# A change to a kernel

A Trainium2 kernel in raw Bass. Each change is traced through the code before it is run; then its result is given, and at the end why.

## The inputs

From the reference program:

~~~python
kernel_name = 'mk_sandwich_d1_jaxref_r8_7b3f67'
_drawn_inputs = setup_inputs
def setup_inputs(seed: int=0):
    np.random.seed(seed)
    _w = jnp.asarray
    def _L0_attn_setup():
        import jax, jax.numpy as jnp
        import numpy as np
        B, S, D, H, HD = (2, 256, 128, 16, 64)
        key = jax.random.key(seed)
        ks = jax.random.split(key, 5)
        sc = 1.0 / np.sqrt(D)
        return {'x': jax.random.normal(ks[0], (B, S, D), jnp.float32), 'Wq': jax.random.normal(ks[1], (D, H, HD), jnp.float32) * sc, 'bq': jnp.zeros((H, HD), jnp.float32), 'Wk': jax.random.normal(ks[2], (D, H, HD), jnp.float32) * sc, 'bk': jnp.zeros((H, HD), jnp.float32), 'Wv': jax.random.normal(ks[3], (D, H, HD), jnp.float32) * sc, 'bv': jnp.zeros((H, HD), jnp.float32), 'Wo': jax.random.normal(ks[4], (H, HD, D), jnp.float32) * (1.0 / np.sqrt(H * HD)), 'bo': jnp.zeros((D,), jnp.float32)}
    _L0_attn_in = _L0_attn_setup()
    def _L0_ffn_setup():
        import jax, jax.numpy as jnp
        import numpy as np
        D_MODEL, D_FF, RANK = (128, 512, 32)
        B, S = (4, 512)
        key = jax.random.key(seed)
        ks = jax.random.split(key, 7)
        return {'x': jax.random.normal(ks[0], (B, S, D_MODEL), dtype=jnp.float32), 'U1': jax.random.normal(ks[1], (D_MODEL, RANK), dtype=jnp.float32) * 0.02, 'V1': jax.random.normal(ks[2], (RANK, D_FF), dtype=jnp.float32) * 0.02, 'b1': jnp.zeros((D_FF,), dtype=jnp.float32), 'U2': jax.random.normal(ks[3], (D_FF, RANK), dtype=jnp.float32) * 0.02, 'V2': jax.random.normal(ks[4], (RANK, D_MODEL), dtype=jnp.float32) * 0.02, 'b2': jnp.zeros((D_MODEL,), dtype=jnp.float32)}
    _L0_ffn_in = _L0_ffn_setup()
    _d = {'L0_attn_x': _L0_attn_in['x'], 'L0_attn_Wq': _L0_attn_in['Wq'], 'L0_attn_bq': _L0_attn_in['bq'], 'L0_attn_Wk': _L0_attn_in['Wk'], 'L0_attn_bk': _L0_attn_in['bk'], 'L0_attn_Wv': _L0_attn_in['Wv'], 'L0_attn_bv': _L0_attn_in['bv'], 'L0_attn_Wo': _L0_attn_in['Wo'], 'L0_attn_bo': _L0_attn_in['bo'], 'L0_ffn_U1': _L0_ffn_in['U1'], 'L0_ffn_V1': _L0_ffn_in['V1'], 'L0_ffn_b1': _L0_ffn_in['b1'], 'L0_ffn_U2': _L0_ffn_in['U2'], 'L0_ffn_V2': _L0_ffn_in['V2'], 'L0_ffn_b2': _L0_ffn_in['b2']}
    _x0 = _d['L0_attn_x']
    _d['L0_attn_x'] = jax.random.normal(jax.random.fold_in(jax.random.key(seed), 1), (2, 2048, 128), dtype=_x0.dtype)
    del _x0
    return _d
def setup_inputs(seed=0):
    import zlib
    import numpy as np
    out = dict(_drawn_inputs(seed))
    spreads = {'L0_attn_bq': (0.0, 0.269),
     'L0_attn_bk': (0.0, 0.8),
     'L0_attn_bv': (0.0, 0.1),
     'L0_attn_bo': (0.0, 0.1),
     'L0_ffn_b1': (0.0, 0.408),
     'L0_ffn_b2': (0.0, 0.1)}
    factors = {'L0_ffn_U1': 8.0, 'L0_ffn_V1': 8.0, 'L0_ffn_U2': 3.36, 'L0_ffn_V2': 2.795}
    for name, (base, spread) in spreads.items():
        noise = np.random.default_rng([zlib.crc32(name.encode()), seed]).standard_normal(out[name].shape)
        drawn = base * np.exp(spread * noise) if base else spread * noise
        out[name] = jnp.asarray(drawn.astype(out[name].dtype))
    for name, factor in factors.items():
        out[name] = (out[name] * factor).astype(out[name].dtype)
    return out
~~~

## The kernel

This version passes the check below. Parts that the changes do not touch are left out, as marked.

~~~python
import concourse.bass as bass
from concourse import mybir
from contextlib import ExitStack
F32 = mybir.dt.float32
F32R = mybir.dt.float32r
ALU = mybir.AluOpType
ACT = mybir.ActivationFunctionType
AX = mybir.AxisListType
P = 128
B, S, D = 2, 2048, 128
H, HD = 16, 64
FF, RANK = 512, 32
EPS = 1e-5
PAIRS = H // 2
T = S // P
CH = 512
NC = S // CH
TC = CH // P
SCALE = float(HD) ** -0.5
UNITS = PAIRS * B
CHUNKS = UNITS * NC
STEPS = CHUNKS * T
DOUBLES = STEPS // 2
PER_CHUNK = T // 2
# ... lines 25 to 30 stand in the diff
V_AT = {(0, 6): (0, 2), (1, 0): (2, 1), (1, 6): (3, 2), (2, 0): (5, 1), (2, 4): (6, 2), (2, 6): (8, 2), (2, 7): (10, 1),
        (3, 0): (11, 1), (3, 4): (12, 1), (3, 6): (13, 2), (3, 7): (15, 1)}
# ... lines 33 to 39 stand in the diff
OWN_V_AT = {(0, 0): (4, 4), (0, 1): (8, 4), (0, 2): (12, 4)}
# ... lines 41 to 58 stand in the diff
    return (u + 1, at[c, d]) if (c, d) in at and u + 1 < UNITS else None
def values_at(u, c, d):
    if u == 0 and (c, d) in OWN_V_AT:
        return 0, *OWN_V_AT[c, d]
# ... lines 63 to 69 stand in the diff
    return [g for g, at in enumerate(stage) if at == n]
def spare_banks():
    out = {}
    def use(*key):
        out[key] = f"r{len(out) % 3}"
    for n in range(DOUBLES):
        G, u, c, d = n // PER_CHUNK, n // (PER_CHUNK * NC), n // PER_CHUNK % NC, n % PER_CHUNK
        if n in LATE_X_AT:
            use("xnT", LATE_X_AT[n])
        for st in (2 * n + LEAD, 2 * n + LEAD + 1):
# ... lines 80 to 84 left out
        if values_at(u, c, d):
            v, t0, nt = values_at(u, c, d)
            use("V", v * T + t0)
        if d == Q_AT and G + 2 < CHUNKS:
            use("Q", G + 2)
        if d == M_AT and G + 1 < CHUNKS:
# ... lines 91 to 132 stand in the diff
    x_v = x.rearrange("b (t p) d -> p (b t) d", p=P)
    out_v = out.rearrange("b (t p) d -> p (b t) d", p=P)
# ... lines 135 to 142 left out
    with ctx:
        def sb(name, shape, dt=F32):
            return ctx.enter_context(nc.sbuf_tensor(name, shape, dt))
        ident = sb("ident", [P, P])
        ones = sb("ones", [P, HD])
# ... lines 148 to 159 left out
        probs = sb("probs", [P, RING, 2, CH])
        total = sb("total", [P, 2, 2, CH])
        denom = sb("denom", [P, 2, CH])
        denom_4 = sb("denom_4", [P, CH // 2])
        denom_col = sb("denom_col", [P, CH // HD])
        o_sb = sb("o_sb", [P, 2, CH])
# ... lines 166 to 177 stand in the diff
        recip_col = sb("recip_col", [P, 2, 2 * TC])
# ... lines 179 to 183 left out
        u1 = sb("u1", [P, SPLIT])
        b1c = sb("b1c", [P, FF // P])
        u2 = sb("u2", [P, FF // P, RANK])
        v2 = sb("v2", [P, D])
        b2r = sb("b2r", [P, D])
# ... lines 189 to 195 stand in the diff
            return ctx.enter_context(nc.psum_tensor(name, shape, F32))
        score_ps = [psum(f"score_ps{n}", [P, 2, CH]) for n in range(2)]
        spare_ps = psum("spare_ps", [P, 3, CH])
        o_ps = psum("o_ps", [P, CH])
        bank = {"s00": score_ps[0][:, 0, :], "s01": score_ps[0][:, 1, :], "s10": score_ps[1][:, 0, :],
# ... lines 201 to 209 left out
        x_in = [s[f"x_in{g}"] for g in range(NG)]
        w_in = [s["w_in0"], s["w_in1"]]
# ... lines 212 to 218 stand in the diff
        out_dma = [f[f"out_dma{j}"] for j in range(4)]
        FFN_W_N = 16 * (3 + 3 + 1 + 1 + FF // P + 1)
        v1_third = v1_split[2 * RANK:SPLIT, :]
        pT = [(k_lo if g < NC else k_hi)[0:SPLIT, 0, g % NC * CH:(g % NC + 1) * CH] for g in range(NG)]
        pT_low = [(k_lo if g < NC else k_hi)[RANK:2 * RANK, 0, g % NC * CH:(g % NC + 1) * CH] for g in range(NG)]
        hT = [v_sb[:, 0].rearrange("p t n -> p (t n)").rearrange("p (f n) -> p f n", f=FF // P),
              xnT[:, 0:S].rearrange("p (f n) -> p f n", f=FF // P)]
# ... lines 226 to 235 stand in the diff
        FIRST_K_BANK = ["s11", "r2"] * 2
        FIRST_Q_BANK = ["r2", "s11"]
# ... lines 238 to 247 left out
        class Pe:
# ... lines 249 to 312 left out
            def max_pair(self, n):
# ... lines 314 to 321 left out
                for h in range(2):
                    last = nc.tensor.matmul(ps[h], q_hi[half(h), G % Q_RING, qt * P:(qt + 1) * P],
# ... lines 324 to 329 left out
            def scores(self, st):
                pe = self.pe
                G, kt, u, b, j = st // T, st % T, st // (T * NC), st // (T * NC) % B, st % 2
# ... lines 333 to 346 left out
                for h in range(2):
                    last = nc.tensor.matmul(score_ps[j][:, h, :], k_lo[half(h), b, keys], q_hi[half(h), G % Q_RING, :],
                                            start=False, stop=True, skip_group_check=True)
                last.then_inc(s["score_ready"], 1)
            def values(self, st):
                pe = self.pe
                G, kt, u, b = st // T, st % T, st // (T * NC), st // (T * NC) % B
                if kt == 0:
                    self.take("o", "o", G)
                if u == 0 and kt % TC == 0:
                    pe.wait_ge(s["v_done"], kt + TC)
                elif st % (T * NC) == 0:
                    pe.wait_ge(s["v_done"], (u + 1) * T)
                pe.wait_ge(s["exp_done"], st + 1)
                for h in range(2):
                    last = nc.tensor.matmul(o_ps[half(h), :], v_sb[:, b, kt, half(h)], probs[:, st % RING, h, :],
                                            start=(kt == 0), stop=(kt == T - 1))
                last.then_inc(s["pv_done"], 1)
            def denominators(self, G):
                self.pe.wait_ge(s["sum_done"], (G + 1) * ADDS)
                self.pe.wait_ge(s["merge_done"], G + 1)
                ps = self.take(SPARE["L", G], "L", G)
                for h in range(2):
                    for k in range(2):
                        at = (2 * h + k) * 32
                        last = nc.tensor.matmul(ps[at:at + 32, 0:CH // 2], ones[:, 0:32],
# ... lines 373 to 385 stand in the diff
                ps = [self.take(SPARE[f"Wo{h}", G], "Wo", G) for h in range(2)]
                for t in range(TC):
                    for h in range(2):
                        last = nc.tensor.matmul(ps[h][:, t * D:(t + 1) * D], o_sb[half(h), G % 2, t * P:(t + 1) * P],
                                                w_o[half(h), G // (B * NC) % 2, :], start=True, stop=True)
                last.then_inc(s["wo_ps_ready"], 1)
            def out_projection(self, G):
                self.pe.wait_ge(s["o_norm_done"], G + 1)
                ps = self.take(SPARE["Wo", G], "Wo", G)
                for t in range(TC):
                    for k in range(2):
                        at0 = t * P + k * HD
                        last = nc.tensor.matmul(ps[half(k), t * D:(t + 1) * D], o_sb[:, G % 2, at0:at0 + HD],
                                                w_o[:, G // (B * NC) % 2, :], start=True, stop=True)
                last.then_inc(s["wo_ps_ready"], 1)
            def transpose_x(self, g):
                ps = self.take(FIRST_XT_BANK[g] if g < NC else SPARE["xnT", g], "xnT", g)
                self.pe.wait_ge(s["xn_done"], TC * (g + 1))
                for t in range(TC):
                    last = nc.tensor.transpose(ps[:, t * P:(t + 1) * P], normalised_x(g)[:, t, :], ident[:])
                last.then_inc(s["xnT_ps_ready"], 1)
            def centre(self):
                self.pe.wait_ge(f["ffn_w_in"], FFN_W_N)
                ps = self.take(SPARE["U",], None, 0)
                for k in range(2):
                    last = nc.tensor.matmul(ps[half(k), 0:SPLIT], ones[:], u1[:], start=True, stop=True)
                last.then_inc(f["f_u1_ps"], 1)
                self.user[SPARE["U",]] = "U", 0
            def xn_columns(self, g):
                self.pe.wait_ge(f["f_xn"], g + 1)
                ps = self.take(SPARE["xT", g], "xT", g)
                for t in range(TC):
                    last = nc.tensor.transpose(ps[:, t * P:(t + 1) * P], xn[:, g % 2, t, :], ident[:])
                last.then_inc(f["f_xT_ps"], 1)
            def low_rank(self, g):
                if g == 0:
                    self.pe.wait_ge(f["f_u1"], 1)
                self.pe.wait_ge(f["f_xT"], g + 1)
                ps = self.take(SPARE["p", g], "p", g)
                nc.tensor.matmul(ps[0:SPLIT, :], u1[:], xnT2[:, g % 2, :], start=True, stop=True).then_inc(f["f_p_ps"], 1)
            def hidden(self, g):
                if g == 0:
                    self.pe.wait_ge(f["v1_split"], 2)
                self.pe.wait_ge(f["f_low"], g + 1)
                for k in range(FF // P):
                    ps = self.take(H_BANKS[k], "h", g * (FF // P) + k)
                    nc.tensor.matmul(ps, v1_split[:, k * P:(k + 1) * P], pT[g], start=True, stop=True).then_inc(f["f_h_ps"], 1)
            def second_rank(self, g):
                ps = self.take(SPARE["q", g], "q", g)
                for k in range(FF // P):
                    self.pe.wait_ge(f["f_h"], g * (FF // P) + k + 1)
                    last = nc.tensor.matmul(ps[k * RANK:(k + 1) * RANK, :], u2[:, k, :], hT[g % 2][:, k, :], start=True, stop=True)
                last.then_inc(f["f_q_ps"], 1)
            def outputs(self, g):
                if g == 0:
                    self.pe.wait_ge(f["f_wc"], 2)
                self.pe.wait_ge(f["f_q"], g + 1)
                ps = self.take(SPARE["z", g], "z", g)
                for t in range(TC):
                    last = nc.tensor.matmul(ps[:, t * D:(t + 1) * D], q_parts[:, g % 2, t * P:(t + 1) * P], v2[:], start=True, stop=True)
                last.then_inc(f["f_z_ps"], 1)
        def pe_program(pe):
# ... lines 448 to 473 left out
            for n in range(DOUBLES):
# ... lines 475 to 487 left out
                if d == Q_AT and G + 2 < CHUNKS:
                    me.project_q(G + 2)
                if d == M_AT and G + 1 < CHUNKS:
# ... lines 491 to 498 stand in the diff
                    me.xn_columns(g)
                for g in ffn_at(n, P_AT):
                    me.low_rank(g)
# ... lines 502 to 544 stand in the diff
        def act_k(act, u, c, name=None):
            n = u * NC + c
            ps = bank[name or SPARE["K", n]]
# ... lines 548 to 553 left out
        def act_q(act, G, name=None):
# ... lines 555 to 560 left out
        def act_m(act, G, name=None):
# ... lines 562 to 564 left out
            nc.scalar.activation(max_rows[:, G % 2, :], bank[name or SPARE["M", G]][0:2 * TC, 0:P], ACT.Copy).then_inc(s["m_evac"], 1)
# ... lines 566 to 576 left out
        def act_exp(act, st):
            act.wait_ge(s["score_ready"], st + 1)
            if st >= RING:
                was = st - RING
                G, kt = was // T, was % T
# ... lines 582 to 600 left out
        def act_xn_columns(act, g):
            if g == 0:
                act.wait_ge(f["ffn_w_in"], FFN_W_N)
                nc.scalar.activation(v1_split[:], v1_f32[:], ACT.Copy).then_inc(f["v1_high"], 1)
            act.wait_ge(f["f_xT_ps"], g + 1)
            if g >= 2:
                act.wait_ge(f["f_p_ps"], g - 1)
            nc.scalar.activation(xnT2[:, g % 2, :], bank[SPARE["xT", g]], ACT.Copy).then_inc(f["f_xT"], 1)
        def act_low_rank(act, g):
            act.wait_ge(f["f_p_ps"], g + 1)
            act.wait_ge(s["score_ready"], (UNITS - 1) * NC * T)
            nc.scalar.activation(pT[g], bank[SPARE["p", g]][0:SPLIT, :], ACT.Copy).then_inc(f["f_p"], 1)
        def act_hidden(act, g):
            if g < 2:
                act.wait_ge(s["pv_done"], (UNITS - 1) * NC * T)
            else:
                act.wait_ge(f["f_q_ps"], g - 1)
            for k in range(FF // P):
                act.wait_ge(f["f_h_ps"], g * (FF // P) + k + 1)
                nc.scalar.activation(hT[g % 2][:, k, :], bank[H_BANKS[k]], ACT.Gelu_apprx_tanh, bias=b1c[:, k:k + 1]).then_inc(f["f_h"], 1)
# ... lines 621 to 636 left out
        def act_copy(act, kind, c, name):
            at = 1 if kind == "K" else 0
            nc.scalar.activation(first_f32(kind, c), bank[name], ACT.Identity, bias=b_qk[:, 0, at:at + 1]).then_inc(s["first_copied"], 1)
        def act_program(act):
# ... lines 641 to 659 left out
            for n in range(DOUBLES):
# ... lines 661 to 678 left out
                for g in ffn_at(n, XT):
                    act_xn_columns(act, g)
                for g in ffn_at(n, P_AT):
# ... lines 682 to 712 stand in the diff
                ins = nc.vector.bn_stats(ln_stats[:, slot, t, :], tiles[t])
            ins.then_inc(stats_sem, 1)
            dve.wait_ge(stats_sem, n + 1)
            for t in range(TC):
                ins = nc.vector.bn_aggr(ln_mv[:, slot, t, :], ln_stats[:, slot, t, :])
            ins.then_inc(mv_sem, 1)
        def normalise(dve, tiles, outs, slot, mv_sem, rstd_sem, out_sem, n):
            dve.wait_ge(mv_sem, n + 1)
            dve.wait_ge(rstd_sem, n + 1)
            for t in range(TC):
                nc.vector.tensor_scalar(outs[t], tiles[t], ln_mv[:, slot, t, 0:1], ln_rstd[:, slot, t:t + 1],
                                        ALU.subtract, ALU.mult).then_inc(out_sem, 1)
# ... lines 725 to 729 left out
        def dve_v(dve, u, t0, nt, name=None):
            at = u * T + t0
            dve.wait_ge(s["v_ps"], at + nt)
            if u >= 2 and t0 == 0:
                dve.wait_ge(s["pv_done"], (u - 1) * NC * T)
            nc.vector.tensor_tensor(v_sb[:, u % B, t0:t0 + nt, :],
                                    bank[name or SPARE["V", at]][:, 0:nt * P].rearrange("p (t n) -> p t n", t=nt),
                                    b_v[:, u // B % 2, :].unsqueeze(1).to_broadcast([P, nt, P]), ALU.add).then_inc(s["v_done"], nt)
        def dve_max(dve, n, h):
# ... lines 739 to 742 left out
            nc.vector.reduce_max(max_part[:, G % 2, h, qt, kc:kc + 1], bank[max_bank(n, h)], AX.X).then_inc(s["max_done"], 1)
# ... lines 744 to 751 left out
        def dve_k(dve, u, c, name=None):
# ... lines 753 to 756 left out
            nc.vector.scalar_tensor_tensor(k_lo[:, u % B, cols], ps, b_qk[:, u // B % 2, 1:2],
                                           k_hi[:, u % B, cols].bitcast(F32), ALU.add, ALU.subtract).then_inc(s["k_split"], 1)
        def dve_q(dve, G, name=None):
            ps = bank[name or SPARE["Q", G]]
            dve.wait_ge(s["q_hi_done"], G + 1)
# ... lines 762 to 778 stand in the diff
            nc.vector.reciprocal(denom_col[:], denom_col[:]).then_inc(s["recip_done"], 1)
        def norm(eng, G):
            eng.wait_ge(s["denom_dma"], 32 * (G + 1))
            eng.wait_ge(s["o_copied"], G + 1)
            eng.tensor_tensor(o_sb[:, G % 2], o_sb[:, G % 2], denom[:, G % 2], ALU.mult).then_inc(s["o_norm_done"], 1)
        def dve_y(dve, G):
# ... lines 785 to 787 left out
            so_far = part
            if G < B * NC:
                dve.wait_ge(s["bo_in"], 16)
                dve.wait_ge(s["xn_done"], TC * (g + 1))
                so_far = bo_sb[:].unsqueeze(1).to_broadcast([P, TC, D])
            nc.vector.tensor_tensor(part, bank[SPARE["Wo", G]].rearrange("p (t n) -> p t n", t=TC), so_far, ALU.add).then_inc(s["y_done"], 1)
        def x1_tile(g):
            return y_acc[:, g * TC:(g + 1) * TC, :]
        def rows_of(tile):
            return [tile[:, t, :] for t in range(TC)]
        def dve_st1(dve, g):
            dve.wait_ge(s["y_done"], (PAIRS * B - B + g // NC) * NC + g % NC + 1)
            if g >= 2:
                dve.wait_ge(f["f_rs1"], g - 1)
# ... lines 802 to 807 stand in the diff
            dve.wait_ge(f["f_wst"], 2)
            for k in range(2):
                nc.vector.bn_aggr(w_mv[:, k, :], w_stats[:, k, :]).then_inc(f["f_wmv"], 1)
# ... lines 811 to 818 stand in the diff
            dve.wait_ge(f["f_yn_late"], TC)
            dve.wait_ge(g_in[g % 2], 16 * (g // 2 + 1))
            nc.vector.tensor_tensor(x1_tile(g), x1_tile(g), xg[:, g % 2], ALU.add).then_inc(f["f_x1_late"], 1)
        def dve_st2(dve, g):
            if g < NG - 1:
                dve.wait_ge(f["f_x1"], g + 1)
            else:
                dve.wait_ge(f["f_x1_late"], 1)
            statistics(dve, rows_of(x1_tile(g)), 2 + g % 2, f["f_st2"], f["f_mv2"], g)
        def over_rows(column):
            return column.unsqueeze(2).to_broadcast([P, TC, D])
        def dve_xn(dve, g):
            dve.wait_ge(f["f_rs2"], g + 1)
            if g >= 2:
                dve.wait_ge(f["f_xT_ps"], g - 1)
            nc.vector.tensor_tensor(xn[:, g % 2], x1_tile(g), over_rows(ln_rstd[:, 2 + g % 2, :]), ALU.mult).then_inc(f["f_xn"], 1)
        def dve_low(dve, g):
            if g == 0:
                dve.wait_ge(f["v1_high"], 1)
                nc.vector.tensor_tensor(v1_third, v1_f32[2 * RANK:SPLIT], v1_third.bitcast(F32), ALU.subtract).then_inc(f["v1_split"], 2)
            dve.wait_ge(f["f_p"], g + 1)
            nc.vector.tensor_tensor(pT_low[g], bank[SPARE["p", g]][RANK:2 * RANK, :], pT_low[g].bitcast(F32),
                                    ALU.subtract).then_inc(f["f_low"], 1)
        def dve_z(dve, g):
# ... lines 843 to 868 stand in the diff
                for t in range(TC):
                    part = x1_tile(G // NC % B * NC + G % NC)[:, t, :]
                    ins = nc.vector.scalar_tensor_tensor(part, bank[SPARE[f"Wo{h}", G]][:, t * D:(t + 1) * D],
                                                         recip_col[:, G % 2, h * TC + t:h * TC + t + 1], part, ALU.mult, ALU.add)
                    if h == 0:
                        ins.then_inc(s["y_half"], 1)
            ins.then_inc(s["y_done"], 1)
        def dve_program(dve):
# ... lines 877 to 885 left out
            for n in range(DOUBLES):
                G, u, c, d = n // PER_CHUNK, n // (PER_CHUNK * NC), n // PER_CHUNK % NC, n % PER_CHUNK
                for g in ffn_at(n, LOW):
                    dve_low(dve, g)
                more = 2 * n + LEAD < STEPS
# ... lines 891 to 897 stand in the diff
                    dve_max(dve, 2 * n + LEAD + 1, 1)
                if d == NEG_MAX_AT and G + 1 < CHUNKS:
                    dve_neg_max(dve, G + 1)
                if values_at(u, c, d):
# ... lines 902 to 910 stand in the diff
                if d == Q_AT and G + 2 < CHUNKS:
                    dve_q(dve, G + 2)
                if n + LATE_STATISTICS in LATE_X_AT:
# ... lines 914 to 968 stand in the diff
            pool.wait_ge(added, n + 1)
            nc.gpsimd.tensor_tensor(ln_rstd[:, slot, :], ln_var[:, slot, :], minus_half[:], ALU.pow).then_inc(rstd_ready, 1)
        def pool_r1(pool, g):
# ... lines 972 to 975 left out
            nc.gpsimd.tensor_scalar(ln_var[:, slot, :], ln_mv[:, slot, :, 1], EPS, None, ALU.add).then_inc(f["f_ep1"], 1)
            nc.gpsimd.tensor_scalar(ln_shift[:, slot, :], ln_mv[:, slot, :, 0], -1.0, None, ALU.mult).then_inc(f["f_nm1"], 1)
            pool.wait_ge(f["f_ep1"], g + 1)
            nc.gpsimd.tensor_tensor(ln_rstd[:, slot, :], ln_var[:, slot, :], minus_half[:], ALU.pow).then_inc(f["f_nm1"], 1)
            pool.wait_ge(f["f_nm1"], 2 * (g + 1))
            nc.gpsimd.tensor_tensor(ln_shift[:, slot, :], ln_shift[:, slot, :], ln_rstd[:, slot, :], ALU.mult).then_inc(f["f_rs1"], 1)
        def pool_x1(pool, g):
            pool.wait_ge(f["f_t1"], TC * (g + 1))
            pool.wait_ge(g_in[g % 2], 16 * (g // 2 + 1))
            nc.gpsimd.tensor_tensor(x1_tile(g), x1_tile(g), xg[:, g % 2], ALU.add).then_inc(f["f_x1"], 1)
        def pool_r2(pool, g):
            if g >= 2:
# ... lines 988 to 1003 stand in the diff
            nc.gpsimd.memset(ident[:], 0.0).then_inc(s["ident_ready"], 1)
# ... lines 1005 to 1007 left out
            nc.gpsimd.memset(ones[:], 1.0).then_inc(s["const_ready"], 1)
            nc.gpsimd.memset(neg_max[:], 0.0).then_inc(s["const_ready"], 1)
            def first_rstd(g):
# ... lines 1011 to 1014 left out
                nc.gpsimd.tensor_scalar(ln_var[:, slot, :], ln_mv[:, slot, :, 1], EPS, None, ALU.add).then_inc(s["eps_added"], 1)
                nc.gpsimd.tensor_scalar(ln_shift[:, slot, :], ln_mv[:, slot, :, 0], -1.0, None, ALU.mult).then_inc(s["minus_mean"], 1)
                pool.wait_ge(s["eps_added"], g + 1)
                nc.gpsimd.tensor_tensor(ln_rstd[:, slot, :], ln_var[:, slot, :], minus_half[:], ALU.pow).then_inc(s["minus_mean"], 1)
                pool.wait_ge(s["minus_mean"], 2 * (g + 1))
                nc.gpsimd.tensor_tensor(ln_shift[:, slot, :], ln_shift[:, slot, :], ln_rstd[:, slot, :], ALU.mult).then_inc(s["rstd_done"], 1)
            for g in range(NC):
                first_rstd(g)
            for kind, c in FIRST_COPIES:
                pool.wait_ge(s["first_copied"], copied(kind, c))
                hi, lo = (k_hi[:, 0, c * CH:(c + 1) * CH], k_lo[:, 0, c * CH:(c + 1) * CH]) if kind == "K" else (q_hi[:, c, :], q_lo[:, c, :])
                nc.gpsimd.tensor_tensor(lo, first_f32(kind, c), hi.bitcast(F32), ALU.subtract).then_inc(s["first_split"], 1)
            for n in range(DOUBLES):
# ... lines 1028 to 1034 stand in the diff
                for g in ffn_at(n, R2):
                    pool_r2(pool, g)
                for st in (2 * n, 2 * n + 1):
# ... lines 1038 to 1051 stand in the diff
                done = (i - 1) * B * NC
                queue.wait_ge(s["k_split"], done - NC)
# ... lines 1054 to 1081 left out
        def sp_ffn_weights(sp):
            thirds = [slice(k * RANK, (k + 1) * RANK) for k in range(3)]
            for k in thirds:
                sp.dma_start(u1[:, k], U1).then_inc(f["ffn_w_in"], 16)
# ... lines 1086 to 1095 left out
        def sp_out(sp, g):
            if g < FIN:
# ... lines 1098 to 1104 stand in the diff
            sp.dma_start(bo_sb[:], bo.partition_broadcast(P)).then_inc(s["bo_in"], 16)
            sp_m(sp, 0)
            for n in range(DOUBLES):
                G, u, c, d = n // PER_CHUNK, n // (PER_CHUNK * NC), n // PER_CHUNK % NC, n % PER_CHUNK
                if u % B == 0 and c == 2 and d == WEIGHTS_AT and u // B + 1 < PAIRS:
# ... lines 1110 to 1118 stand in the diff
                for g in ffn_at(n, ST1):
# ... lines 1120 to 1123 left out
            for j in range(4):
                sp.wait_ge(out_dma[j], 16 * (NG // 4))
# ... lines 1126 to 1158 left out
~~~

## The check

Each version is built for the chip and then run in the instruction-level simulator with its race detector on. The run must end, and the outputs must be finite and agree with the reference within bounds. A version can fail by a data race, a semaphore race, a deadlock, NaN or inf, wrong values, a read of memory that it has not written, or a refusal by the build. The simulator fills memory that was never written with NaN and refuses most reads of bytes that still belong to an earlier tile. The race detector takes semaphore waits and drains, with what follows from them, as order. Queue order serves between TensorE's matmuls and transposes, except in the row-tile case below; on another engine it does not order a compute instruction's write after an earlier compute instruction's read, whatever the distance. It also counts as data races, when nothing orders them, two engines on one PSUM bank and 32-partition quadrant, reads included; two matmuls from different row tiles of one tiling mode into one bank and quadrant; and two Pool instructions in which different Q7 cores both read or both write the same 16 partitions, the cores being counted from each operand's start partition. A wait on an engine's compute instruction covers its earlier compute instructions. Most reads of SBUF or PSUM bytes last written under another tensor's name are refused, padding included.

## Change 1, to the kernel above

~~~diff
--- before.py
+++ after.py
@@ -25,6 +25,7 @@
 RING = 8
 Q_RING = 4
 SHARE, GROUP = 192, 4
+LAST_SHARE, LAST_TILES = 384, 2
 LEAD = 22
 ADDS = T - 1
 K_AT = {(0, 4): 0, (0, 7): 1, (1, 4): 2, (1, 7): 3}
@@ -33,7 +34,11 @@
 MERGE_AT, L_AT, DENOM_OUT_AT, RECIP_AT, NEG_MAX_AT, NORM_AT = 2, 3, 4, 5, 4, 7
 Q_AT, M_AT = 2, 5
 PART_AT = {3: 0, 5: 1, 6: 2, 1: -1}
-WO_AT, LAST_BUT_ONE_AT = 1, 508
+WO_AT = 1
+COLUMN_CHUNKS = 3
+COLUMNS_AT = {8 * (CHUNKS - 2) + 3: CHUNKS - 3, 8 * (CHUNKS - 1) + 1: CHUNKS - 2}
+HEADS_AT = {8 * (CHUNKS - 2) + 5: CHUNKS - 3, 8 * (CHUNKS - 1) + 2: CHUNKS - 2}
+LAST_PART_AT = {0: -1, 2: 0, 4: 1, 6: 2, 7: 3}
 WEIGHTS_AT = 2
 FIRST_K_AT = {(1, 4): 0, (1, 7): 1, (2, 0): 2, (2, 4): 3}
 FIRST_V_AT = {(2, 7): (0, 4), (3, 0): (4, 4), (3, 4): (8, 4), (3, 7): (12, 4)}
@@ -41,18 +46,18 @@
 LATE_X_AT = {7: 4, 9: 5, 11: 6, 16: 7}
 LATE_STATISTICS, LATE_RSTD, LATE_NORMALISE = 4, 3, 2
 NG = B * NC
-ST1 = [467, 475, 483, 491, 498, 505, 509]
-R1 = [468, 476, 484, 492, 499, 506, 510]
-T1 = [470, 478, 486, 494, 501, 507, 511]
-X1 = [471, 479, 487, 495, 502, 508]
-ST2 = [473, 481, 489, 497, 504, 510]
-R2 = [474, 482, 490, 498, 505, 511]
-XN = [476, 484, 492, 500, 507]
-XT = [477, 485, 493, 501, 508]
-P_AT = [480, 486, 494, 502, 509]
-LOW = [481, 487, 495, 503, 510]
-CENTRE_AT = 462
-FIN = 3
+ST1 = [468, 476, 484, 492, 500, 502, 507]
+R1 = [469, 477, 485, 493, 501, 503, 508]
+T1 = [470, 478, 486, 494, 502, 504, 509]
+X1 = [471, 479, 487, 495, 503, 505, 510]
+ST2 = [472, 480, 488, 496, 504, 506, 511]
+R2 = [473, 481, 489, 497, 505, 507]
+XN = [479, 487, 495, 501, 506, 508]
+XT = [480, 488, 496, 502, 507, 509]
+P_AT = [487, 495, 500, 503, 508, 510]
+LOW = [488, 496, 501, 504, 509, 511]
+CENTRE_AT = 464
+FIN = 4
 SPLIT = 3 * RANK
 def keys_at(u, c, d):
     at = K_AT if u else FIRST_K_AT
@@ -63,7 +68,7 @@
     at = V_AT if u else FIRST_V_AT
     return (u + 1, *at[c, d]) if (c, d) in at and u + 1 < UNITS else None
 def projected_at(G, d):
-    if d == WO_AT and G >= 2:
+    if d == WO_AT and 2 <= G < CHUNKS + 2 - COLUMN_CHUNKS:
         return G - 2
     return None
 def ffn_at(n, stage):
@@ -91,42 +96,24 @@
             use("M", G + 1)
         if projected_at(G, d) is not None:
             use("Wo", projected_at(G, d))
-        if n == LAST_BUT_ONE_AT:
-            use("Wo0", CHUNKS - 2)
-            use("Wo1", CHUNKS - 2)
+        if n in HEADS_AT:
+            use("Wo0", HEADS_AT[n])
+            use("Wo1", HEADS_AT[n])
         if n == CENTRE_AT:
             use("U")
         for g in ffn_at(n, XT):
             use("xT", g)
         for g in ffn_at(n, P_AT):
             use("p", g)
-        if d == L_AT and G:
+        if d == L_AT and 0 < G <= CHUNKS - COLUMN_CHUNKS:
             use("L", G - 1)
-    use("xT", 5)
-    use("q", 0)
-    use("p", 5)
-    use("L", CHUNKS - 1)
-    use("Wo0", CHUNKS - 1)
-    use("Wo1", CHUNKS - 1)
-    use("xT", 6)
-    use("q", 1)
-    use("z", 0)
-    use("p", 6)
-    use("q", 2)
-    use("z", 1)
-    use("q", 3)
-    use("z", 2)
-    use("q", 4)
-    use("z", 3)
-    use("xT", 7)
-    use("q", 5)
-    use("z", 4)
-    use("p", 7)
-    use("q", 6)
-    use("z", 5)
-    use("z", 6)
-    use("q", 7)
-    use("z", 7)
+        if n in COLUMNS_AT:
+            use("L", COLUMNS_AT[n])
+    order = [("xT", 6), ("L", CHUNKS - 1), ("Wo0", CHUNKS - 1), ("Wo1", CHUNKS - 1), ("q", 0), ("p", 6), ("z", 0), ("q", 1), ("z", 1),
+             ("q", 2), ("z", 2), ("xT", 7), ("q", 3), ("p", 7), ("z", 3), ("q", 4), ("z", 4), ("q", 5), ("z", 5), ("q", 6), ("z", 6),
+             ("q", 7), ("z", 7)]
+    for k, key in enumerate(order):
+        out[key] = ("r0", "r1", "r2", "o")[k % 4]
     return out
 SPARE = spare_banks()
 def build(nc, x, Wq, bq, Wk, bk, Wv, bv, Wo, bo, U1, V1, b1, U2, V2, b2, out):
@@ -166,12 +153,12 @@
         max_part = sb("max_part", [P, 2, 2, TC, NC])
         neg_max = sb("neg_max", [P, 2, HD])
         max_rows = sb("max_rows", [2 * TC, 2, P])
-        part_sum = sb("part_sum", [P, T // GROUP, SHARE])
-        ln_stats = sb("ln_stats", [P, 6, TC, 6])
-        ln_mv = sb("ln_mv", [P, 6, TC, 2])
-        ln_rstd = sb("ln_rstd", [P, 6, TC])
-        ln_shift = sb("ln_shift", [P, 6, TC])
-        ln_var = sb("ln_var", [P, 6, TC])
+        part_sum = sb("part_sum", [P, T // GROUP, LAST_SHARE])
+        ln_stats = sb("ln_stats", [P, 4 + NG, TC, 6])
+        ln_mv = sb("ln_mv", [P, 4 + NG, TC, 2])
+        ln_rstd = sb("ln_rstd", [P, 4 + NG, TC])
+        ln_shift = sb("ln_shift", [P, 4 + NG, TC])
+        ln_var = sb("ln_var", [P, 4 + NG, TC])
         minus_half = sb("minus_half", [P, TC])
         xg = sb("xg", [P, 2, TC, D])
         bo_sb = sb("bo_sb", [P, D])
@@ -189,7 +176,6 @@
         xn = sb("xn", [P, 2, TC, D])
         xnT2 = sb("xnT2", [P, 2, CH])
         q_parts = sb("q_parts", [P, 2, CH])
-        z_sb = sb("z_sb", [P, 4, TC, D])
         m_dram = nc.dram_tensor("m_scratch", (2, 2 * TC, P), F32, kind="Internal").ap()
         denom_dram = nc.dram_tensor("denom_scratch", (2, CH), F32, kind="Internal").ap()
         def psum(name, shape):
@@ -212,7 +198,7 @@
         m_dma = [s["m_dma0"], s["m_dma1"]]
         W_DMA_N = 7 * 16
         f_names = """v1_high v1_split f_low f_u1_ps f_u1 f_wst f_wmv f_wc f_ep1 f_nm1 f_ep2 f_ep3 ffn_w_in g_in0 g_in1 f_st1 f_mv1 f_rs1 f_t1 f_yn_late f_x1 f_x1_late f_st2 f_mv2
-            f_rs2 f_xn f_xn_late f_xT_ps f_xT f_p_ps f_p f_h_ps f_h f_q_ps f_q f_z_ps f_z f_st3 f_mv3 f_rs3 f_zn f_zn_late f_out f_out_late
+            f_rs2 f_xn f_xT_ps f_xT f_p_ps f_p f_h_ps f_h f_q_ps f_q f_z_ps f_z f_st3 f_mv3 f_rs3 f_zn f_out f_out_late
             out_dma0 out_dma1 out_dma2 out_dma3""".split()
         f = {n: ctx.enter_context(nc.semaphore(n)) for n in f_names}
         g_in = [f["g_in0"], f["g_in1"]]
@@ -226,10 +212,14 @@
         H_BANKS = ["s00", "s01", "s10", "s11"]
         first_probs = probs[:].rearrange("p r h n -> p r (h n)")
         first_xn = first_probs[:, :, 0:CH].rearrange("p r (t d) -> p r t d", t=TC)
+        def z_tile(g):
+            return probs[:, g // 2, g % 2, :].rearrange("p (t d) -> p t d", t=TC)
+        def share(G):
+            return LAST_SHARE if G == CHUNKS - 1 else SHARE
         def normalised_x(g):
             return first_xn[:, g] if g < NC else xn[:, g % 2]
         def first_f32(kind, c):
-            return first_probs[:, c, CH:2 * CH] if kind == "K" else z_sb[:, c].rearrange("p t d -> p (t d)")
+            return first_probs[:, c, CH:2 * CH] if kind == "K" else q_parts[:, c, :]
         def half(h):
             return slice(h * HD, (h + 1) * HD)
         FIRST_XT_BANK = ["o", "s10"] * 2
@@ -373,13 +363,20 @@
                                                 total[:, G % 2, h, k * (CH // 2):(k + 1) * (CH // 2)], start=True, stop=True)
                 last.then_inc(s["denom_ps_ready"], 1)
             def column_denominators(self, G):
-                self.pe.wait_ge(s["sum_done"], (G + 1) * ADDS)
+                last_tiles = LAST_TILES if G == CHUNKS - 1 else 0
+                self.pe.wait_ge(s["sum_done"], (G + 1) * ADDS - last_tiles)
                 self.pe.wait_ge(s["merge_done"], G + 1)
+                if last_tiles:
+                    self.pe.wait_ge(s["exp_done"], STEPS)
                 ps = self.take(SPARE["L", G], "L", G)
                 for h in range(2):
                     for t in range(TC):
-                        last = nc.tensor.matmul(ps[:, h * TC + t:h * TC + t + 1], total[:, G % 2, h, t * P:(t + 1) * P], ones[:, 0:1],
-                                                start=True, stop=True)
+                        queries = slice(t * P, (t + 1) * P)
+                        column = ps[:, h * TC + t:h * TC + t + 1]
+                        last = nc.tensor.matmul(column, total[:, G % 2, h, queries], ones[:, 0:1], start=True, stop=not last_tiles)
+                        for st in range((G + 1) * T - last_tiles, (G + 1) * T):
+                            last = nc.tensor.matmul(column, probs[:, st % RING, h, queries], ones[:, 0:1],
+                                                    start=False, stop=st == STEPS - 1)
                 last.then_inc(s["denom_ps_ready"], 1)
             def head_projections(self, G):
                 self.pe.wait_ge(s["o_copied"], G + 1)
@@ -491,8 +488,8 @@
                     me.transpose_max(G + 1)
                 if projected_at(G, d) is not None:
                     me.out_projection(projected_at(G, d))
-                if n == LAST_BUT_ONE_AT:
-                    me.head_projections(CHUNKS - 2)
+                if n in HEADS_AT:
+                    me.head_projections(HEADS_AT[n])
                 if n == CENTRE_AT:
                     me.centre()
                 for g in ffn_at(n, XT):
@@ -502,43 +499,41 @@
                 if n:
                     me.values(2 * n - 2)
                     me.values(2 * n - 1)
-                if d == L_AT and 0 < G < CHUNKS - 1:
+                if d == L_AT and 0 < G <= CHUNKS - COLUMN_CHUNKS:
                     me.denominators(G - 1)
-                elif d == L_AT and G:
-                    me.column_denominators(G - 1)
+                if n in COLUMNS_AT:
+                    me.column_denominators(COLUMNS_AT[n])
             for k in range(FF // P):
                 me.user[H_BANKS[k]] = "exp", STEPS - 2 + k // 2
+            me.values(STEPS - 2)
             me.hidden(0)
-            me.values(STEPS - 2)
             me.values(STEPS - 1)
-            me.xn_columns(5)
+            me.xn_columns(6)
+            me.column_denominators(CHUNKS - 1)
             me.hidden(1)
+            me.head_projections(CHUNKS - 1)
             me.second_rank(0)
-            me.low_rank(5)
-            me.column_denominators(CHUNKS - 1)
-            me.head_projections(CHUNKS - 1)
-            me.xn_columns(6)
+            me.low_rank(6)
             me.hidden(2)
+            me.outputs(0)
             me.second_rank(1)
-            me.outputs(0)
-            me.low_rank(6)
             me.hidden(3)
+            me.outputs(1)
             me.second_rank(2)
-            me.outputs(1)
             me.hidden(4)
+            me.outputs(2)
+            me.xn_columns(7)
             me.second_rank(3)
-            me.outputs(2)
+            me.low_rank(7)
             me.hidden(5)
+            me.outputs(3)
             me.second_rank(4)
-            me.outputs(3)
-            me.xn_columns(7)
             me.hidden(6)
+            me.outputs(4)
             me.second_rank(5)
-            me.outputs(4)
-            me.low_rank(7)
+            me.hidden(7)
+            me.outputs(5)
             me.second_rank(6)
-            me.outputs(5)
-            me.hidden(7)
             me.outputs(6)
             me.second_rank(7)
             me.outputs(7)
@@ -682,31 +677,29 @@
                     act_low_rank(act, g)
                 if d == 0 and G:
                     act_o(act, G - 1)
-                if d == L_AT and 0 < G < CHUNKS - 1:
+                if d == L_AT and 0 < G <= CHUNKS - COLUMN_CHUNKS:
                     act_denom(act, G - 1)
             nc.scalar.activation(first_gelu[:], b1c[:, 0:1], ACT.Gelu_apprx_tanh)
             act_hidden(act, 0)
-            act_xn_columns(act, 5)
             act_o(act, CHUNKS - 1)
+            act_xn_columns(act, 6)
             act_hidden(act, 1)
             act_second_rank(act, 0)
-            act_low_rank(act, 5)
+            act_low_rank(act, 6)
             act_hidden(act, 2)
             act_second_rank(act, 1)
-            act_xn_columns(act, 6)
             act_hidden(act, 3)
-            act_low_rank(act, 6)
             act_second_rank(act, 2)
             act_hidden(act, 4)
+            act_xn_columns(act, 7)
             act_second_rank(act, 3)
+            act_low_rank(act, 7)
             act_hidden(act, 5)
             act_second_rank(act, 4)
-            act_xn_columns(act, 7)
             act_hidden(act, 6)
             act_second_rank(act, 5)
-            act_low_rank(act, 7)
+            act_hidden(act, 7)
             act_second_rank(act, 6)
-            act_hidden(act, 7)
             act_second_rank(act, 7)
         def statistics(dve, tiles, slot, stats_sem, mv_sem, n):
             for t in range(TC):
@@ -762,17 +755,21 @@
             nc.vector.scalar_tensor_tensor(q_lo[:, G % Q_RING, :], ps, b_qk[:, G // (B * NC) % 2, 0:1],
                                            q_hi[:, G % Q_RING, :].bitcast(F32), ALU.add, ALU.subtract).then_inc(s["q_split"], 1)
         def dve_part(dve, k):
-            dve.wait_ge(s["exp_done"], (k + 1) * GROUP)
+            G, tiles = k // (T // GROUP), GROUP
+            if k == CHUNKS * (T // GROUP) - 1:
+                tiles = GROUP - LAST_TILES
+            dve.wait_ge(s["exp_done"], k * GROUP + tiles)
             if k % (T // GROUP) == 0 and k:
-                dve.wait_ge(s["merge_done"], k // (T // GROUP))
+                dve.wait_ge(s["merge_done"], G)
             at = k * GROUP % RING
-            nc.vector.tensor_reduce(part_sum[:, k % (T // GROUP), :], probs[:, at:at + GROUP, 0, 0:SHARE].rearrange("p r n -> p n r"),
+            nc.vector.tensor_reduce(part_sum[:, k % (T // GROUP), 0:share(G)],
+                                    probs[:, at:at + tiles, 0, 0:share(G)].rearrange("p r n -> p n r"),
                                     AX.X, ALU.add).then_inc(s["part_done"], 1)
         def dve_merge(dve, G):
             dve.wait_ge(s["part_done"], (G + 1) * (T // GROUP))
             if G >= 2:
                 dve.wait_ge(s["denom_ps_ready"], G - 1)
-            nc.vector.tensor_reduce(total[:, G % 2, 0, 0:SHARE], part_sum[:].rearrange("p g n -> p n g"),
+            nc.vector.tensor_reduce(total[:, G % 2, 0, 0:share(G)], part_sum[:, :, 0:share(G)].rearrange("p g n -> p n g"),
                                     AX.X, ALU.add).then_inc(s["merge_done"], 1)
         def dve_recip(dve, G):
             dve.wait_ge(s["col_dma"], 16 * (G + 1))
@@ -802,6 +799,9 @@
             statistics(dve, rows_of(x1_tile(g)), g % 2, f["f_st1"], f["f_mv1"], g)
         def dve_centre(dve):
             dve.wait_ge(f["ffn_w_in"], FFN_W_N)
+            dve.wait_ge(f["f_u1_ps"], 1)
+            nc.vector.scalar_tensor_tensor(u1[:], bank[SPARE["U",]][:, 0:SPLIT], -1.0 / D, u1[:], ALU.mult, ALU.add).then_inc(f["f_u1"], 1)
+        def dve_centre_last(dve):
             weights2 = [v2[:], b2r[:]]
             for k in range(2):
                 nc.vector.bn_stats(w_stats[:, k, :], weights2[k]).then_inc(f["f_wst"], 1)
@@ -811,8 +811,6 @@
             dve.wait_ge(f["f_wmv"], 2)
             for k in range(2):
                 nc.vector.tensor_scalar(weights2[k], weights2[k], w_mv[:, k, 0:1], None, ALU.subtract).then_inc(f["f_wc"], 1)
-            dve.wait_ge(f["f_u1_ps"], 1)
-            nc.vector.scalar_tensor_tensor(u1[:], bank[SPARE["U",]][:, 0:SPLIT], -1.0 / D, u1[:], ALU.mult, ALU.add).then_inc(f["f_u1"], 1)
         def dve_last_x1(dve):
             g = NG - 1
             normalise(dve, rows_of(x1_tile(g)), rows_of(x1_tile(g)), g % 2, f["f_mv1"], f["f_rs1"], f["f_yn_late"], g)
@@ -843,26 +841,22 @@
             dve.wait_ge(f["f_z_ps"], g + 1)
             if g == 0:
                 dve.wait_ge(f["f_wc"], 2)
-            if g >= 4:
-                dve.wait_ge(out_dma[g % 4], 16 * (g // 4))
-            nc.vector.tensor_tensor(z_sb[:, g % 4], bank[SPARE["z", g]].rearrange("p (t d) -> p t d", t=TC),
+            nc.vector.tensor_tensor(z_tile(g), bank[SPARE["z", g]].rearrange("p (t d) -> p t d", t=TC),
                                     b2r[:].unsqueeze(1).to_broadcast([P, TC, D]), ALU.add).then_inc(f["f_z"], 1)
             dve.wait_ge(f["f_z"], g + 1)
-            if 2 <= g < FIN + 2:
-                dve.wait_ge(f["f_zn"], g - 1)
-            statistics(dve, rows_of(z_sb[:, g % 4]), 4 + g % 2, f["f_st3"], f["f_mv3"], g)
+            statistics(dve, rows_of(z_tile(g)), 4 + g, f["f_st3"], f["f_mv3"], g)
         def dve_out(dve, g):
-            z = z_sb[:, g % 4]
+            z = z_tile(g)
             dve.wait_ge(f["f_rs3"], g + 1)
             for t in range(TC):
-                nc.vector.scalar_tensor_tensor(z[:, t, :], z[:, t, :], ln_rstd[:, 4 + g % 2, t:t + 1], x1_tile(g)[:, t, :],
+                nc.vector.scalar_tensor_tensor(z[:, t, :], z[:, t, :], ln_rstd[:, 4 + g, t:t + 1], x1_tile(g)[:, t, :],
                                                ALU.mult, ALU.add).then_inc(f["f_out_late"], 1)
         def dve_head_y(dve, G):
             dve.wait_ge(s["denom_ps_ready"], G + 1)
             nc.vector.reciprocal(recip_col[:, G % 2, :], bank[SPARE["L", G]][:, 0:2 * TC]).then_inc(s["denom_copied"], 1)
             dve.wait_ge(s["denom_copied"], G + 1)
             dve.wait_ge(s["wo_ps_ready"], G + 1)
-            first = (G - (CHUNKS - 2)) * TC
+            first = (G - (CHUNKS - COLUMN_CHUNKS)) * TC
             for h in range(2):
                 if h:
                     dve.wait_ge(s["y_half"], first + TC)
@@ -891,7 +885,7 @@
                 if more:
                     dve_max(dve, 2 * n + LEAD, 0)
                     dve_max(dve, 2 * n + LEAD, 1)
-                if d == RECIP_AT and 0 < G < CHUNKS - 1:
+                if d == RECIP_AT and 0 < G <= CHUNKS - COLUMN_CHUNKS:
                     dve_recip(dve, G - 1)
                 if more:
                     dve_max(dve, 2 * n + LEAD + 1, 0)
@@ -902,9 +896,10 @@
                     dve_v(dve, *values_at(u, c, d))
                 if projected_at(G, d) is not None:
                     dve_y(dve, projected_at(G, d))
-                if d in PART_AT and (G or PART_AT[d] >= 0):
-                    dve_part(dve, G * (T // GROUP) + PART_AT[d])
-                if d == MERGE_AT and G:
+                part_at = LAST_PART_AT if G == CHUNKS - 1 else PART_AT
+                if d in part_at and (G or part_at[d] >= 0):
+                    dve_part(dve, G * (T // GROUP) + part_at[d])
+                if d == (0 if G == CHUNKS - 1 else MERGE_AT) and G:
                     dve_merge(dve, G - 1)
                 if keys_at(u, c, d):
                     dve_k(dve, *keys_at(u, c, d))
@@ -914,55 +909,51 @@
                     dve_x_statistics(dve, LATE_X_AT[n + LATE_STATISTICS])
                 if n == CENTRE_AT:
                     dve_centre(dve)
-                if n == LAST_BUT_ONE_AT:
-                    dve_head_y(dve, CHUNKS - 2)
+                if n in HEADS_AT:
+                    dve_head_y(dve, HEADS_AT[n])
                 for g in ffn_at(n, ST1):
                     dve_st1(dve, g)
                 for g in ffn_at(n, ST2):
                     dve_st2(dve, g)
                 for g in ffn_at(n, XN):
                     dve_xn(dve, g)
-            dve_xn(dve, 5)
-            dve_part(dve, STEPS // GROUP - 1)
             dve_merge(dve, CHUNKS - 1)
-            dve_st2(dve, 6)
-            dve_low(dve, 5)
             dve_xn(dve, 6)
+            dve_centre_last(dve)
             dve_head_y(dve, CHUNKS - 1)
             dve_st1(dve, 7)
+            dve_low(dve, 6)
             dve_z(dve, 0)
             dve_last_x1(dve)
             dve_st2(dve, 7)
-            dve_low(dve, 6)
             dve_z(dve, 1)
             dve_xn(dve, 7)
             dve_z(dve, 2)
+            dve_low(dve, 7)
             dve_z(dve, 3)
-            dve_low(dve, 7)
-            dve_out(dve, 3)
             dve_z(dve, 4)
+            dve_z(dve, 5)
             dve_out(dve, 4)
-            dve_z(dve, 5)
+            dve_z(dve, 6)
             dve_out(dve, 5)
-            dve_z(dve, 6)
+            dve_z(dve, 7)
             dve_out(dve, 6)
-            dve_z(dve, 7)
             dve_out(dve, 7)
-        def others(tile):
-            return tile.rearrange("p h n -> p (h n)")[:, SHARE:]
+        def others(tile, G):
+            return tile.rearrange("p h n -> p (h n)")[:, share(G):]
         def pool_add(pool, st):
             G, kt = st // T, st % T
-            if kt == 0:
+            if kt == 0 or st >= STEPS - LAST_TILES:
                 return
             pool.wait_ge(s["exp_done"], st + 1)
             if kt == 1:
                 if G >= 2:
                     pool.wait_ge(s["denom_ps_ready"], G - 1)
-                so_far = others(probs[:, (st - 1) % RING])
+                so_far = others(probs[:, (st - 1) % RING], G)
             else:
                 pool.wait_ge(s["sum_done"], G * ADDS + kt - 1)
-                so_far = others(total[:, G % 2])
-            nc.gpsimd.tensor_tensor(others(total[:, G % 2]), so_far, others(probs[:, st % RING]), ALU.add).then_inc(s["sum_done"], 1)
+                so_far = others(total[:, G % 2], G)
+            nc.gpsimd.tensor_tensor(others(total[:, G % 2], G), so_far, others(probs[:, st % RING], G), ALU.add).then_inc(s["sum_done"], 1)
         def inverse_deviation(pool, slot, mv_ready, added, rstd_ready, n):
             pool.wait_ge(mv_ready, n + 1)
             nc.gpsimd.tensor_scalar(ln_var[:, slot, :], ln_mv[:, slot, :, 1], EPS, None, ALU.add).then_inc(added, 1)
@@ -988,16 +979,13 @@
                 pool.wait_ge(f["f_xn"], g - 1)
             inverse_deviation(pool, 2 + g % 2, f["f_mv2"], f["f_ep2"], f["f_rs2"], g)
         def pool_r3(pool, g):
-            if g >= FIN + 2:
-                pool.wait_ge(f["f_out_late"], TC * (g - FIN - 1))
-            inverse_deviation(pool, 4 + g % 2, f["f_mv3"], f["f_ep3"], f["f_rs3"], g)
+            inverse_deviation(pool, 4 + g, f["f_mv3"], f["f_ep3"], f["f_rs3"], g)
+        def pool_scale(pool, g):
+            pool.wait_ge(f["f_rs3"], g + 1)
+            nc.gpsimd.tensor_tensor(z_tile(g), z_tile(g), over_rows(ln_rstd[:, 4 + g, :]), ALU.mult).then_inc(f["f_zn"], 1)
         def pool_out(pool, g):
-            z = z_sb[:, g % 4]
-            pool_r3(pool, g)
-            pool.wait_ge(f["f_rs3"], g + 1)
-            nc.gpsimd.tensor_tensor(z, z, over_rows(ln_rstd[:, 4 + g % 2, :]), ALU.mult).then_inc(f["f_zn"], 1)
             pool.wait_ge(f["f_zn"], g + 1)
-            nc.gpsimd.tensor_tensor(z, z, x1_tile(g), ALU.add).then_inc(f["f_out"], 1)
+            nc.gpsimd.tensor_tensor(z_tile(g), z_tile(g), x1_tile(g), ALU.add).then_inc(f["f_out"], 1)
         def pool_program(pool):
             nc.gpsimd.memset(minus_half[:], -0.5).then_inc(s["half_ready"], 1)
             pool.wait_ge(s["half_ready"], 1)
@@ -1028,7 +1016,7 @@
                 G, u, c, d = n // PER_CHUNK, n // (PER_CHUNK * NC), n // PER_CHUNK % NC, n % PER_CHUNK
                 if n + LATE_RSTD in LATE_X_AT:
                     first_rstd(LATE_X_AT[n + LATE_RSTD])
-                if d == NORM_AT and 0 < G < CHUNKS - 1:
+                if d == NORM_AT and 0 < G <= CHUNKS - COLUMN_CHUNKS:
                     norm(pool, G - 1)
                 for g in ffn_at(n, R1):
                     pool_r1(pool, g)
@@ -1038,14 +1026,23 @@
                     pool_add(pool, st)
                 for g in ffn_at(n, X1):
                     pool_x1(pool, g)
-            pool_x1(pool, 6)
             pool_r2(pool, 6)
             pool_r1(pool, 7)
+            pool_r3(pool, 0)
+            pool_scale(pool, 0)
+            pool_r2(pool, 7)
             pool_out(pool, 0)
-            pool_r2(pool, 7)
+            pool_r3(pool, 1)
+            pool_scale(pool, 1)
             pool_out(pool, 1)
+            pool_r3(pool, 2)
+            pool_scale(pool, 2)
+            pool_r3(pool, 3)
             pool_out(pool, 2)
-            for g in range(FIN, NG):
+            pool_scale(pool, 3)
+            pool_r3(pool, 4)
+            pool_out(pool, 3)
+            for g in range(5, NG):
                 pool_r3(pool, g)
         def weights(queue, i):
             if i >= 2:
@@ -1098,7 +1095,7 @@
                 sp.wait_ge(f["f_out"], g + 1)
             else:
                 sp.wait_ge(f["f_out_late"], TC * (g - FIN + 1))
-            sp.dma_start(out_v[:, g * TC:(g + 1) * TC, :], z_sb[:, g % 4]).then_inc(out_dma[g % 4], 16)
+            sp.dma_start(out_v[:, g * TC:(g + 1) * TC, :], z_tile(g)).then_inc(out_dma[g % 4], 16)
         def sp_program(sp):
             for g in range(NG):
                 sp.dma_start(y_acc[:, g * TC:(g + 1) * TC, :], x_v[:, g * TC:(g + 1) * TC, :]).then_inc(x_in[g], 16)
@@ -1110,9 +1107,9 @@
                     weights(sp, u // B + 1)
                 if n == DOUBLES - 2 * NC * PER_CHUNK:
                     sp_ffn_weights(sp)
-                if d == DENOM_OUT_AT and 0 < G < CHUNKS - 1:
+                if d == DENOM_OUT_AT and 0 < G <= CHUNKS - COLUMN_CHUNKS:
                     sp_denom_out(sp, G - 1)
-                if d == RECIP_AT and 0 < G < CHUNKS - 1:
+                if d == RECIP_AT and 0 < G <= CHUNKS - COLUMN_CHUNKS:
                     sp_denom_back(sp, G - 1)
                 if d == M_AT and G + 1 < CHUNKS:
                     sp_m(sp, G + 1)
~~~

### Trace

1. The hunks in order.
 - Constants: `LAST_SHARE, LAST_TILES`; `WO_AT`, `COLUMN_CHUNKS = 3`, `COLUMNS_AT`, `HEADS_AT`, `LAST_PART_AT`; new FFN stage tables; `FIN = 4`.
 - `projected_at` and `spare_banks`: column "L" and head "Wo0"/"Wo1" keys move, and the tail list cycles over r0, r1, r2, o.
 - Buffers: `part_sum` is widened, the `ln_*` tiles get 4 + NG slots, `z_sb` is removed, `z_tile` lies in `probs`, and `first_f32` of kind Q lies in `q_parts`.
 - PE: `column_denominators` adds two probs tiles per column; head projections and the tail are reordered.
 - ACT: tail order and the `act_denom` range.
 - DVE: share, merge, the centre split, z without the ring waits, `dve_head_y`, and the tail.
 - Pool: `pool_add` share, `pool_r3`/`pool_scale`/`pool_out`. SP: ranges.

2. Numbers: UNITS = 16, CHUNKS = 64, STEPS = 1024, DOUBLES = 512, PER_CHUNK = 8. `COLUMNS_AT` = {499: 61, 505: 62}; `HEADS_AT` = {501: 61, 506: 62}. Ordinary denominators now cover chunks 0..60 (`0 < G <= 61`). `projected_at` covers G = 2..62, so chunks 0..60. Norm, recip and the DMA ranges match, so each chunk is handled once.

3. Do the sums of the last chunk agree? Pool adds steps kt = 1..13, which is 13 = ADDS - 2, the value in `(G + 1) * ADDS - last_tiles`. DVE part 255 reads slots 4 and 5; PE adds slots 6 and 7 after `exp_done` reaches 1024. Columns 0:384 of head 0 come from the merge, the rest from Pool. Each column's group closes (`stop=st == STEPS - 1`) before the next `start=True` clears the bank's bits, so clearing bits, not data, harms nothing. Closed.

4. Could the merge's wider write to `total[:, 1, 0, 192:384]` meet Pool's old sums of chunk 61? The merge of chunk 63 waits for `denom_ps_ready` ≥ 62, and chunk 61's denominators waited for `sum_done`. Closed.

5. Does the last chunk's part schedule stall? Part -1 and the merge are at n = 504, then parts 0, 1, 2, 3 at 506, 508, 510, 511. Part 3 needs `exp_done` = 1020 + 2 = 1022, reached by the exps of n = 510. An exp of step 1016 reuses the slot of step 1008, in part 0, issued at 506. No cycle from these lines; `act_exp`'s own waits are partly left out.

6. Does `z_tile` race with probs readers? z uses slots 0..3, last holding steps 1016..1019. `dve_z(0)` follows `dve_head_y(63)`, which waits for `denom_ps_ready` = 64; PE had waited for `sum_done` and `merge_done` there. That covers Pool and the DVE reduce; PE's value matmuls precede `f_z_ps`. Closed.

7. Is `recip_col[:, 1]` rewritten for chunk 63 while chunk 61's reads are open? `dve_st1(5)` at n = 502 waits for `y_done` = (16 - 2 + 1)·4 + 1 + 1 = 62, which chunk 61's last read raises. Closed. `y_half` thresholds are 4, 8, 12 with `first` = 0, 4, 8. Closed.

8. Spare banks rotate by `f"r{len(out) % 3}"`, so a key takes the bank of the key three before it. Who frees the bank of ("L", 61)? PE fills it at n = 499 at the end of the iteration (`if n in COLUMNS_AT`). `act_denom` no longer covers chunk 61, so the only reader is `dve_head_y(61)`, whose reciprocal raises `denom_copied`. DVE issues that at n = 501 (`if n in HEADS_AT`). The bank is therefore held through the whole of iteration 500.

9. Which keys are drawn in iteration 500? `for st in (2 * n + LEAD, 2 * n + LEAD + 1)` gives steps 1022 and 1023, both below STEPS, so the max pairs still run: `more = 2 * n + LEAD < STEPS` is 1022 < 1024. The body of that loop is left out. The loop over st exists in `spare_banks`, and DVE reads `bank[max_bank(n, h)]` for two heads; the placing of `dve_low` ahead of `dve_max`, one iteration after `P_AT`, also fits max pairs drawing from the same three banks. With ("L", 61) in bank x, max 1022 would take x+1 and x+2, and max 1023 head 0 takes x.

10. Does PE then wait on something DVE cannot reach? PE at n = 500 needs bank x for step 1023, so `take` must see chunk 61's L bank released, `denom_copied` ≥ 62. DVE at n = 500 issues `dve_max(dve, 2 * n + LEAD + 1, 0)`, which needs PE's scores of step 1023. The reciprocal of chunk 61 stands behind it in the DVE program at n = 501. PE waits for DVE and DVE waits for PE. The Trainium skill's PSUM page gives no hardware release: it says to guard a bank by semaphores, and the VectorE queue is strict FIFO.

11. Does the finding rest on two keys per step? With one key per step, 1022 and 1023 take x+1 and x+2, and ("p", 2), at `P_AT[2]` = 500, takes x. PE's `low_rank(2)` then waits for `denom_copied`. DVE passes its maxima, and iteration 501 begins with `LOW[2]` = 501: `dve_low(2)` waits for `f_p` ≥ 3, which needs `low_rank(2)`. `dve_head_y(61)` comes later in the same iteration, so the cycle closes here too. Only with no max key would bank x be reached first at n = 501 by "Wo1", where the reciprocal is issued before DVE's wait on `wo_ps_ready`; that case would run.

12. Was this shape present before the change? Chunk 62's L key stood at d = 3 of the last chunk, n = 507, and its heads at 508, after the max pairs ended at n = 500. Earlier L keys were emptied by `act_denom` in the same iteration. The new 505/506 pair also lies after the maxima. Only the 499/501 pair has a busy iteration in between.

13. Other places, briefly. Tail order against PE: xT6, L63, Wo0, Wo1, q0, p6, z0, q1, z1 and so on agree. Bank "o" is freed by `act_o(63)`, issued before ACT's later waits. `ln_*` slots 4 + g reach 11 of 12. FFN stages for g = 5 run 502, 503, 504, 505, 506, 507, 508, 509, 510, 511 in dependency order. `dve_centre_last` precedes `dve_z(0)`, where `f_wc` is awaited.

14. Weighing: races and values close on the printed lines. The bank of ("L", 61), held from 499 to 501 across iteration 500, makes PE and DVE wait on each other if the left-out loop body draws at least one bank per max step, as its header strongly suggests. The forecast is a deadlock near n = 500; the remaining doubt is the omitted body and `take`.

Verdict before the run: it deadlocks (chance of passing: 17 in 100).

### Result

The version deadlocked.

~~~text
DeadlockException: Deadlock detected!
simulate(): machine quiescent with 11 timeline(s) still parked — deadlock:
  Core 0: PE waits for DVE, DVE waits for PE.
  Core 0: PE is stuck at I-35949 (EventSemaphore, just before kernel.py:313): denom_copied (Sem145) is 61 and must be >= 62. DVE I-18856 (Reciprocal, kernel.py:856) would add 1, but comes 15 instructions after I-18834, where DVE is stuck; 2 more instructions would add to it.
  Core 0: DVE is stuck at I-18834 (TensorReduce, kernel.py:736): max_ready (Sem156) is 1023 and must be >= 1024. PE I-35951 (Matmult, kernel.py:313) would add 1, but comes 2 instructions after I-35949, where PE is stuck.
  Core 0: ACT is stuck at I-12418 (EventSemaphore, just before kernel.py:607): f_p_ps (Sem187) is 2 and must be >= 3. PE I-35954 (Matmult, kernel.py:422) would add 1, but comes 4 instructions after I-35949, where PE is stuck; 5 more instructions would add to it.
  Core 0: SP is stuck at I-955 (EventSemaphore, just before kernel.py:1064): m_evac (Sem133) is 63 and must be >= 64. ACT I-12
~~~

## Trying a fix

Steps 8 to 10 found this: PE waits for `denom_copied` >= 62 before chunk 61's L bank serves a maximum of `max_ready` 1024, while DVE, stuck at 1023, has the reciprocal 15 instructions later. The fill at 499 can come after the last maxima.

~~~diff
--- before.py
+++ after.py
@@ -37,5 +37,5 @@
 WO_AT = 1
 COLUMN_CHUNKS = 3
-COLUMNS_AT = {8 * (CHUNKS - 2) + 3: CHUNKS - 3, 8 * (CHUNKS - 1) + 1: CHUNKS - 2}
+COLUMNS_AT = {8 * (CHUNKS - 2) + 4: CHUNKS - 3, 8 * (CHUNKS - 1) + 1: CHUNKS - 2}
 HEADS_AT = {8 * (CHUNKS - 2) + 5: CHUNKS - 3, 8 * (CHUNKS - 1) + 2: CHUNKS - 2}
 LAST_PART_AT = {0: -1, 2: 0, 4: 1, 6: 2, 7: 3}
~~~

The L key of chunk 61 is now drawn and filled at the end of iteration 500, behind the last maxima and `low_rank(2)`. At 501 M takes another bank; Wo1 reuses the L bank, and DVE reaches the reciprocal without needing Wo1. Later keys keep their banks, and `denom_ps_ready` still precedes the waits at 504. The remaining risk is the tail, which has not run yet, and the left-out `take` and `act_exp` bodies. Chance of passing: 77 in 100.

The patched version passed the check.

The patched version passed, so the cycle between PE and DVE is gone, and the tail, which the failing version never reached, ran clean; it was not run on a chip. The patch cures the fault by a new place in program order, with no added wait. It fills the L bank of chunk 61 one iteration later and leaves its heads at 501; the 505/506 pair already lies past the maxima and needs no mending.

## Why change 1 failed

Two in-order programs stop when each waits for an instruction that stands behind the other's wait. The code and the message give that rule. Before the change ACT emptied the earlier L banks in the iteration that filled them, and chunk 62's L bank was filled only after the last maxima. The change left chunk 61's fill at 499 but gave the emptying to DVE at 501, behind the maxima of iteration 500. A chip would hang as well (not run); the VectorE queue is strict FIFO by the Trainium skill's PSUM page.

The trace in hindsight. The forecast was right, and steps 8 to 10 decided it. Step 11 names one wrong key: at n = 501, where d is `M_AT`, `use("M", G + 1)` draws ("M", 63) before the heads, so with no max key bank x would go to "Wo0", not "Wo1"; that case would still run, and the forecast does not rest on it. Steps 9 to 11 leaned on the left-out body of the bank loop and on `take`. The result settles that doubt for the case of step 9: PE stops before the matmuls for step 1023, so the `low_rank(2)` case of step 11 was not what stopped it first. Step 12's contrast holds, and the patched version gives chunk 61 the order that chunk 62 had: the fill follows the last maxima. No second fault was named, and the run of the patched version showed none.

To carry over. When a change moves who empties a rotated PSUM bank, list every key drawn between the fill and the emptying instruction, and find the first that returns to the bank. Check that the emptying engine does not wait earlier in its own program, directly or through another engine, for that key's work or for anything that the filling engine issues behind it.
